# A change to a kernel

A Trainium2 kernel in Tile. Each change is traced through the code before it is run; then its result is given, and at the end why.

## The inputs

From the reference program:

~~~python
kernel_name = 'mk_conv_preact_d2_conv_nchw16_601811'
def setup_inputs(seed: int = 0):
    np.random.seed(seed)
    _w = jnp.asarray
    def _rec_inputs():
        import jax
        import jax.numpy as jnp
        _gk = jax.random.key(seed)
        x = -0.0003929 + 0.9999 * jax.random.normal(jax.random.fold_in(_gk, 1), (16, 16, 256, 256), jnp.float32)
        return x
    x = _rec_inputs()
    def _L0_conv_setup():
        import jax, jax.numpy as jnp
        import numpy as np
        K_SIZE = 3
        PAD = K_SIZE // 2
        def _diag_L(n, k):
            half = k // 2
            d = np.zeros(n, dtype=np.float32)
            d[:half] = 1.0
            d[n - half:] = 1.0
            if 2 * half < k:
                d[half] = 1.0
            return d
        def _circular_pad(w, H, W, k, p):
            w = jnp.roll(jnp.pad(jnp.flip(w, -1), ((0, 0), (0, 0), (0, 0), (0, W - k))), -p, axis=-1)
            w = jnp.roll(jnp.pad(jnp.flip(w, -2), ((0, 0), (0, 0), (0, H - k), (0, 0))), -p, axis=-2)
            return w
        key = jax.random.key(seed)
        kx, kw = jax.random.split(key)
        x = jax.random.normal(kx, (16, 16, 256, 256), dtype=jnp.float32)
        weight = jax.random.normal(kw, (16, 16, 3, 3), dtype=jnp.float32) * (2.0 / (16 * 9)) ** 0.5
        return {'x': x, 'weight': weight}
    _L0_conv_all = _L0_conv_setup()
    _L0_conv_in = {k: v for k, v in _L0_conv_all.items() if k in ('weight', )}
    del _L0_conv_all
    def _L1_conv_setup():
        import jax, jax.numpy as jnp
        import numpy as np
        TWO_PI = 2.0 * np.pi
        def _fftfreq(n, d):
            k = (jnp.arange(n) + n // 2) % n - n // 2
            return k.astype(jnp.float32) / (n * d)
        key = jax.random.key(seed)
        ks = jax.random.split(key, 7)
        B, Cin, Cout, Ny, Nx, M1, M2 = (16, 16, 16, 256, 256, 4, 4)
        scale = 1.0 / (Cin * Cout)
        def crand(k, shape):
            kr, ki = jax.random.split(k)
            return (scale * jax.random.uniform(kr, shape) + 1j * scale * jax.random.uniform(ki, shape)).astype(jnp.complex64)
        x = jax.random.normal(ks[0], (B, Cin, Ny, Nx), dtype=jnp.float32)
        ty = jnp.arange(Ny, dtype=jnp.float32).reshape(1, Ny)
        tx = jnp.arange(Nx, dtype=jnp.float32).reshape(1, Nx)
        weights_pole1 = crand(ks[1], (Cin, Cout, M1))
        weights_pole2 = crand(ks[2], (Cin, Cout, M2))
        weights_residue = crand(ks[3], (Cin, Cout, M1, M2))
        return {'x': x, 'ty': ty, 'tx': tx, 'weights_pole1': weights_pole1, 'weights_pole2': weights_pole2, 'weights_residue': weights_residue}
    _L1_conv_all = _L1_conv_setup()
    _L1_conv_in = {k: v for k, v in _L1_conv_all.items() if k in ('ty', 'tx', 'weights_pole1', 'weights_pole2', 'weights_residue', )}
    del _L1_conv_all
    return {
        "x": x,
        "L0_conv_weight": _L0_conv_in["weight"],
        "L1_conv_ty": _L1_conv_in["ty"],
        "L1_conv_tx": _L1_conv_in["tx"],
        "L1_conv_weights_pole1": _L1_conv_in["weights_pole1"],
        "L1_conv_weights_pole2": _L1_conv_in["weights_pole2"],
        "L1_conv_weights_residue": _L1_conv_in["weights_residue"],
    }
~~~

## The kernel

This version passes the check below. Parts that the changes do not touch are left out, as marked.

~~~python
from contextlib import ExitStack
import numpy as np
import concourse.bass as bass
import concourse.tile as tile
from concourse import mybir
from concourse._compat import with_exitstack
FP = mybir.dt.float32
AF = mybir.ActivationFunctionType
ALU = mybir.AluOpType
AX = mybir.AxisListType
PSUM = bass.MemoryType.PSUM
DRAM = bass.MemoryType.DRAM
B = 16
C = 16
N = 256
P = 128
PI = float(np.pi)
@with_exitstack
def conv_then_laplace_kernel(ctx: ExitStack, tc: tile.TileContext, a: dict, out: bass.AP):
    nc = tc.nc
    x = a["x"]
    cp = ctx.enter_context(tc.tile_pool(name="const", bufs=1))
    dp = ctx.enter_context(tc.tile_pool(name="scratch", bufs=1, space=DRAM))
    def const(name, shape, src=None):
        t = cp.tile(shape, FP, name=name, tag=name)
        nc.sync.dma_start(out=t, in_=a[name] if src is None else src)
        return t
# ... lines 28 to 30 left out
    o2 = cp.tile([P, B, 2, 16], FP, name="o2", tag="o2")
    proj = cp.tile([P, 2, B, 16, 2], FP, name="proj", tag="proj")
    jmat = cp.tile([P, 3, P], FP, name="jmat", tag="jmat")
    vD = [dp.tile([2, P, C, N], FP, name=f"vD{b}", tag=f"vD{b}") for b in range(B)]
    aD = dp.tile([P, 2 * C, N * B], FP, name="aD", tag="aD")
    yD = dp.tile([P, 2 * C, 4, 4, 16 * B], FP, name="yD", tag="yD")
    cD = dp.tile([P, 4, 8, N], FP, name="cD", tag="cD")
    hD = dp.tile([7, 2, C * C * 4], FP, name="hD", tag="hD")
    eD = [dp.tile([n, P, C, 2, P], FP, name=f"eD{n}", tag=f"eD{n}") for n in (2, 1)]
    def omega(o, k, d):
        nc.vector.tensor_scalar(o, k, d, 2.0 * PI, ALU.mult, ALU.mult)
    step = cp.tile([P, 2, 2], FP, name="step", tag="step")
    nc.sync.dma_start(out=step[:, 0], in_=a["ty"][:, 0:2].to_broadcast([P, 2]))
    nc.sync.dma_start(out=step[:, 1], in_=a["tx"][:, 0:2].to_broadcast([P, 2]))
    rd = cp.tile([P, 2], FP, name="rd", tag="rd")
    nc.vector.tensor_tensor(rd, step[:, :, 1], step[:, :, 0], ALU.subtract)
    nc.vector.tensor_scalar(rd, rd, float(N), None, ALU.mult)
    nc.vector.reciprocal(rd, rd)
    ptab = ExitStack()
    tp = ptab.enter_context(tc.tile_pool(name="tables", bufs=1))
    vmr = tp.tile([P, 2, B, C], FP, name="vmr", tag="vmr")
    tabE = tp.tile([P, C + 1, P], FP, name="tabE", tag="tabE")
    tabO = tp.tile([P, C + 1, P], FP, name="tabO", tag="tabO")
    hB = tp.tile([P, 2, C, P], FP, name="hB", tag="hB")
    coef = [tp.tile([P, C, 4, 4, 2], FP, name=f"coef{j}", tag=f"coef{j}") for j in range(2)]
# ... lines 56 to 58 left out
    wp = p1.enter_context(tc.tile_pool(name="conv_w", bufs=1))
    xp = p1.enter_context(tc.tile_pool(name="xt", bufs=5))
    vp = p1.enter_context(tc.tile_pool(name="vt", bufs=4))
    fp = p1.enter_context(tc.tile_pool(name="v_sums", bufs=2))
    jp = p1.enter_context(tc.tile_pool(name="junk", bufs=1))
    sp = p1.enter_context(tc.tile_pool(name="stats", bufs=2))
    sw = p1.enter_context(tc.tile_pool(name="setup", bufs=1))
    pc = p1.enter_context(tc.tile_pool(name="p_conv", bufs=6, space=PSUM))
    pst = p1.enter_context(tc.tile_pool(name="p_stat", bufs=1, space=PSUM))
    psu = p1.enter_context(tc.tile_pool(name="p_setup", bufs=1, space=PSUM))
    p1.enter_context(tc.manual_schedule())
    def load_x(b, h):
        t = xp.tile([P, 18, N + 2], FP, name="xt", tag="xt")
        nc.sync.dma_start(out=t, in_=x[b][:, 16 * h : 16 * h + 18])
        return t
    halves = {0: [load_x(0, 0)]}
    def load1(name, shape, pool=wp):
        t = pool.tile(shape, FP, name=name, tag=name)
        nc.sync.dma_start(out=t, in_=a[name])
        return t
    wband = load1("wband", [P, 2, 3, 32], tp)
    imask = load1("imask", [P, 2, 3, 32], tp)
    g128 = load1("g128", [P, P], tp)
    m16 = load1("m16", [P, C], tp)
    halves[0].append(load_x(0, 1))
    halves[1] = [load_x(1, h) for h in range(2)]
    nc.sync.dma_start(out=jmat, in_=a["jmat"])
    ones = tp.tile([P, P], FP, name="ones", tag="ones")
    nc.vector.memset(ones, 1.0)
    wsum = wp.tile([P, 4, 32], FP, name="wsum", tag="wsum")
    def sum_taps():
        nc.vector.tensor_reduce(wsum[:, 0], wband.rearrange("p h t m -> p m (h t)"), AX.X, ALU.add)
        nc.vector.tensor_scalar(wsum[:, 0], wsum[:, 0], 0.25, None, ALU.mult)
        for c in range(1, 4):
            nc.vector.tensor_copy(wsum[:, c], wsum[:, 0])
    def newton(sd, var, tmp):
        nc.vector.reciprocal(tmp, sd)
        nc.vector.tensor_tensor(tmp, tmp, var, ALU.mult)
        nc.vector.tensor_tensor(sd, sd, tmp, ALU.add)
        nc.vector.tensor_scalar(sd, sd, 0.5, None, ALU.mult)
    def x_stats(b):
        st = sp.tile([P, C, 6], FP, name="xst", tag="xst")
        def moments(j):
            r0 = 1 + 2 * (j % 8)
            nc.vector.bn_stats(st[:, j, :], halves[b][j // 8][:, r0 : r0 + 2, 1 : N + 1])
        for j in range(8):
            yield 38 - j, lambda: moments(j)
        for j in range(8, C):
            yield 33 - j // 2, lambda: moments(j)
        q = sp.tile([P, 12], FP, name="xq", tag="xq")
        mean, pvar, mu, d, e, var, sd, tmp, r, nb, bias = (q[:, j : j + 1] for j in range(11))
        yield 24, lambda: nc.vector.bn_aggr(q[:, 0:2], st)
        def spread(lhs, rhs):
            ps = pst.tile([P, 512], FP, name="ps_stat", tag="ps_stat")
            nc.tensor.matmul(ps[:, 0:1], lhsT=lhs, rhs=rhs, start=True, stop=True)
            return ps[:, 0:1]
        ps = []
        yield 18, lambda: ps.append(spread(g128, mean))
        def about_mean():
            nc.vector.tensor_copy(mu, ps[0])
            nc.vector.tensor_tensor(d, mean, mu, ALU.subtract)
            nc.vector.scalar_tensor_tensor(e, d, d, pvar, ALU.mult, ALU.add)
        yield 17, about_mean
        yield 14, lambda: ps.append(spread(g128, e))
        def root():
            nc.vector.tensor_scalar(var, ps[1], 1e-5, None, ALU.add)
            nc.scalar.activation(sd, var, AF.Sqrt)
        yield 12, root
        wc = sp.tile([P, 2, 3, 32], FP, name="wc", tag="wc")
        def conv_weights():
            newton(sd, var, tmp)
            nc.vector.reciprocal(r, sd)
            nc.vector.scalar_tensor_tensor(
                wc.rearrange("p h t m -> p (h t m)"),
                wband.rearrange("p h t m -> p (h t m)"),
                r,
                imask.rearrange("p h t m -> p (h t m)"),
                ALU.mult,
                ALU.add,
            )
            nc.vector.tensor_scalar(nb, mu, r, -1.0, ALU.mult, ALU.mult)
        yield 9, conv_weights
        yield 5, lambda: ps.append(spread(wsum.rearrange("p c m -> p (c m)"), nb))
        def biases():
            nc.vector.tensor_copy(bias, ps[2])
            nc.vector.tensor_scalar(shift[:, b : b + 1], mu, -1.0, None, ALU.mult)
            ready[b] = wc, bias
        yield 3, biases
    vst = tp.tile([P, B, 4, 6], FP, name="vst", tag="vst")
    sums = tp.tile([P, 2, B, 12], FP, name="sums", tag="sums")
    shift = tp.tile([P, B], FP, name="shift", tag="shift")
    def mirror(g, b, u, lo, hi):
        both = fp.tile([P, 2, 2, N], FP, name="vsum", tag="vsum")
        nc.vector.tensor_tensor(both, lo, hi, ALU.add)
        nc.vector.tensor_tensor(lo, lo, hi, ALU.subtract)
        folded.append((g + 3, b, u, (both, lo)))
    def conv(g):
        for c in range(4):
            for r in range(4):
                at = g if r < 2 else g - 3
                if not 0 <= at < 24 * B:
                    continue
                b, u, n = at // 24, at // 6 % 4, at % 6
                phase, tap = n // 3, n % 3
                if n == 0 and c == 0:
                    acc[r] = pc.tile([P, 2, N], FP, name="ps_conv", tag="ps_conv")
                q = 8 * (u % 2) + c + phase + (r < 2)
                rows = slice(32 * r, 32 * r + 32)
                nc.tensor.matmul(
                    acc[r][32 * c : 32 * c + 32],
                    lhsT=ready[b][0][rows, phase, tap],
                    rhs=halves[b][u // 2][rows, q : q + 5 : 4, 2 - tap : 2 - tap + N],
                    start=n == 0,
                    stop=n == 5,
                )
        for r in (0, 1) if g % 6 == 5 else (2, 3) if g % 6 == 2 else ():
            at = g if r < 2 else g - 3
            if not 0 <= at < 24 * B:
                continue
            b, u = at // 24, at // 6 % 4
            if r % 2 == 0:
                vt = vp.tile([P, 2, 2, N], FP, name="vt", tag="vt")
                acc["v", r // 2] = vt
            col = slice(3 * u + r - 1, 3 * u + r)
            by_sums = {"accum_out": sums[:, 0, b, col]} if r else {}
            nc.scalar.activation(vt[:, r % 2], acc[r], AF.Identity, bias=ready[b][1], **by_sums)
            if r == 0:
                later.append((g + 2, lambda b=b, u=u, v=vt[:, 0]: nc.vector.bn_stats(vst[:, b, u], v)))
            if r % 2 == 0:
                continue
            for k in (1,) if r == 1 else (2, 3):
                col = slice(3 * u + k - 1, 3 * u + k)
                junk = jp.tile([P, 2, N], FP, name="junk", tag="junk")
                nc.scalar.activation(
                    junk,
                    vt[:, k % 2],
                    AF.Square,
                    bias=shift[:, b : b + 1],
                    accum_out=sums[:, 1, b, col],
                )
            if r == 3:
                later.append((g + 2, lambda g=g, b=b, u=u, lo=acc["v", 0], hi=vt: mirror(g, b, u, lo, hi)))
        while later and (later[0][0] <= g or g >= 24 * B + 2):
            later.pop(0)[1]()
        if g % 24 == 4 and g >= 24:
            nc.vector.bn_aggr(ms[:, g // 24 - 1], vst[:, g // 24 - 1])
        while folded and (folded[0][0] <= g or g >= 24 * B + 2):
            _, b, u, tiles = folded.pop(0)
            for j, t in enumerate(tiles):
                for r in range(2):
                    y = 64 * r + 16 * u
                    nc.sync.dma_start(
                        out=vD[b][j, y : y + 16].rearrange("(t y) c x -> (y c) t x", t=2),
                        in_=t[:, r],
                    )
    ms = tp.tile([P, B, 2], FP, name="ms", tag="ms")
    vs = tp.tile([P, 6, B], FP, name="vs", tag="vs")
    vrhs = tp.tile([P, 2, B, C], FP, name="vrhs", tag="vrhs")
    def v_stats(b0, b1, bank):
        bs, nb = slice(b0, b1), b1 - b0
        n = 12.0 * 512
        m1, v1 = ms[:, bs, 0], ms[:, bs, 1]
        m2, v2, d, mean, mu, e = (vs[:, j, bs] for j in range(6))
        tt, ts, st = (
            nc.vector.tensor_tensor,
            nc.vector.tensor_scalar,
            nc.vector.scalar_tensor_tensor,
        )
        nc.vector.tensor_reduce(m2, sums[:, 0, bs], AX.X, ALU.add)
        nc.vector.tensor_reduce(v2, sums[:, 1, bs], AX.X, ALU.add)
        ts(m2, m2, 1 / n, None, ALU.mult)
        tt(d, m2, shift[:, bs], ALU.add)
        tt(d, d, d, ALU.mult)
        st(v2, v2, 1 / n, d, ALU.mult, ALU.subtract)
        st(mean, m2, 3.0, m1, ALU.mult, ALU.add)
        ts(mean, mean, 0.25, None, ALU.mult)
        yield
        ps = bank()[:, 0:nb]
        nc.tensor.matmul(ps, lhsT=g128, rhs=mean, start=True, stop=True)
        yield
        nc.vector.tensor_copy(mu, ps)
        for m, v in ((m1, v1), (m2, v2)):
            tt(d, m, mu, ALU.subtract)
            tt(d, d, d, ALU.mult)
            tt(v, v, d, ALU.add)
        st(e, v2, 3.0, v1, ALU.mult, ALU.add)
        ts(e, e, 0.25, None, ALU.mult)
        r = vrhs[:, :, bs]
        shape = [P, nb, C]
        for j, z in enumerate((mean, e)):
            tt(
                r[:, j],
                m16.unsqueeze(1).to_broadcast(shape),
                z.unsqueeze(2).to_broadcast(shape),
                ALU.mult,
            )
        yield
        ps = bank()[:, 0 : 2 * nb * C]
        nc.tensor.matmul(
            ps, lhsT=ones, rhs=r.rearrange("p s b c -> p s (b c)"), start=True, stop=True
        )
        yield
        pm, pv = (
            ps[:, nb * C * j : nb * C * (j + 1)].rearrange("p (b c) -> p b c", b=nb)
            for j in range(2)
        )
        var, sd = r[:, 0], r[:, 1]
        ts(var, pv, 1e-5, None, ALU.add)
        nc.scalar.activation(sd, var, AF.Sqrt)
        ts(vmr[:, 1, bs], pm, -4.0, None, ALU.mult)
        yield
        newton(sd, var, vmr[:, 0, bs])
        nc.vector.reciprocal(vmr[:, 0, bs], sd)
    def make_poles():
        pz = sw.tile([P, 64, 16], FP, name="s_pz", tag="s_pb")
# ... lines 274 to 276 left out
        yield
        tt, st = nc.vector.tensor_tensor, nc.vector.scalar_tensor_tensor
        top = sw.tile([P, 2], FP, name="s_top", tag="s_top")
        nc.vector.tensor_scalar(top, rd, 2.0 * PI * P, None, ALU.mult)
        tt(r2, re, re, ALU.mult)
        tt(t, im, im, ALU.mult)
        tt(m, r2, t, ALU.add)
        tt(sq, r2, t, ALU.subtract)
        st(nb, re, -2.0, im, ALU.mult, ALU.mult)
        for side in range(2):
            e = slice(8 * side, 8 * side + 8)
# ... lines 288 to 290 left out
        nc.vector.reciprocal(qi, qi)
        st(qr, re, -1.0, qi, ALU.mult, ALU.mult)
        tt(qi, qi, t, ALU.mult)
        nc.vector.tensor_scalar(im, im, -1.0, None, ALU.mult)
        yield
        nc.sync.dma_start(
            out=hD.rearrange("c s (p e) -> p (c s) e", e=8),
            in_=pz[:, 0:7].rearrange("p c (s e) -> p (c s) e", e=8),
        )
        yield
        yield
    def make_hat(side):
        hatT = wp.tile([P, 6 * N], FP, name="hatT", tag="hatT")
        hatT = hatT[:, 0 : 2 * N].rearrange("p (j e t) -> p j e t", j=2, e=2)
        nc.sync.dma_start(out=hatT, in_=a[f"hatT{side}"])
        om = sw.tile([P, 3], FP, name="s_kcol", tag="s_kcol")
        nc.sync.dma_start(out=om[:, 0:1], in_=a["kcol"])
        om1, om2, scale = (om[:, j : j + 1] for j in range(3))
        to = ((tabE[:, 1:], tabO[:, :C]), (hB[:, 0], hB[:, 1]))[side]
        n = C * C * 2
        for half in range(2):
            tags = "s_re0", "s_re1", "s_pb", "s_im0", "s_im1", "s_den0", "s_den1"
            tiles = [
                sw.tile([P, 2 * n if t == "s_pb" else n], FP, name=t, tag=t)[:, 0:n] for t in tags
            ]
            pr, npi, m, sq, nb, g, b2 = tiles
            at = slice(half * n, half * n + n)
            for j in range(5):
                nc.sync.dma_start(out=tiles[j], in_=hD[j, side, at].partition_broadcast(P))
            yield
            yield
            if half == 0:
                omega(om1, om1, rd[:, side : side + 1])
                nc.vector.tensor_tensor(om2, om1, om1, ALU.mult)
                nc.vector.tensor_scalar(scale, cols[:, 17:18], -1.0, 1.0, ALU.mult, ALU.add)
                nc.vector.tensor_tensor(scale, scale, om1, ALU.add)
                nc.vector.tensor_scalar(hatT[:, 1], hatT[:, 1], scale, None, ALU.mult)
            yield
            nc.scalar.activation(g, sq, AF.Square, bias=om2)
            nc.scalar.activation(b2, nb, AF.Square)
            yield
            nc.gpsimd.tensor_tensor(g, g, b2, ALU.add)
            yield
            nc.vector.reciprocal(g, g)
            yield
            for z in (pr, npi, nb):
                nc.gpsimd.tensor_tensor(z, z, g, ALU.mult)
            yield
            nc.vector.scalar_tensor_tensor(sq, sq, om2, g, ALU.add, ALU.mult)
            yield
            nc.vector.scalar_tensor_tensor(pr, m, om2, pr, ALU.add, ALU.mult)
            nc.vector.scalar_tensor_tensor(npi, m, om2, npi, ALU.subtract, ALU.mult)
            for j, z in ((5, sq), (6, nb)):
                nc.sync.dma_start(out=z[0:1], in_=hD[j, side, at].unsqueeze(0))
            yield
            yield
            for eo in range(2):
                hv = to[eo].rearrange("p i (m r) -> p i m r", r=2)[:, 8 * half : 8 * half + 8]
                for ri, parts in enumerate(((pr, sq), (npi, nb))):
                    ps = psu.tile([P, 512], FP, name="ps_setup", tag="ps_setup")
                    for j, src in enumerate(parts):
                        nc.tensor.matmul(
                            ps, lhsT=hatT[:, j, eo], rhs=src, start=j == 0, stop=j == 1
                        )
                    yield
                    nc.scalar.copy(hv[:, :, :, ri], ps.rearrange("p (i m) -> p i m", i=8))
                    yield
    def make_coef():
        rs = sw.tile([P, C, 4, 2], FP, name="s_rs", tag="s_th")
        nc.sync.dma_start(out=rs, in_=a["res_kq"])
        yield
        yield
        u = sw.tile([P, 4, C, 4], FP, name="s_u", tag="s_rn")
        m0, m1 = cols[:, 0:1], cols[:, 1:2]
        rr, ri = rs[:, :, :, 0], rs[:, :, :, 1]
        nc.vector.tensor_scalar(u[:, 0], rr, m0, None, ALU.mult)
        nc.vector.tensor_scalar(u[:, 1], ri, m0, None, ALU.mult)
        nc.vector.tensor_scalar(u[:, 2], ri, m1, None, ALU.mult)
        nc.vector.tensor_scalar(u[:, 3], rr, m1, None, ALU.mult)
        nc.vector.tensor_tensor(u[:, 0], u[:, 0], u[:, 2], ALU.subtract)
        nc.vector.tensor_tensor(u[:, 1], u[:, 1], u[:, 3], ALU.add)
        nc.vector.tensor_scalar(u[:, 2], u[:, 1], -1.0, None, ALU.mult)
        for k in range(4):
            mk = cols[:, 12 + k : 13 + k]
            for part, s, src in ((0, 0, 0), (0, 1, 2), (1, 0, 1), (1, 1, 0)):
                nc.vector.tensor_scalar(coef[part][:, :, k, :, s], u[:, src], mk, None, ALU.mult)
        yield
    def make_exps(which):
        pl = sw.tile([P, C, 2], FP, name="s_pl", tag="s_pl")
        nc.sync.dma_start(out=pl, in_=a[f"pole_e{which + 1}"])
        t = sw.tile([P, N], FP, name="s_t", tag="s_t")
        nc.sync.dma_start(out=t, in_=a[("ty", "tx")[which]].to_broadcast([P, N]))
        sign, phase, turns = (cols[:, 2 + 3 * which + j : 3 + 3 * which + j] for j in range(3))
        pim = sw.tile([P, C], FP, name="s_pim", tag="s_pim")
        nc.vector.tensor_scalar(pim, pl[:, :, 1], sign, None, ALU.mult)
        yield
        for q in range(8):
            th = sw.tile([P, 2, N], FP, name="s_th", tag="s_th")
            rn = sw.tile([P, 2, N], FP, name="s_rn", tag="s_rn")
            ex = sw.tile([P, 2, N], FP, name="s_ex", tag=f"s_ex{q % 2}")
            for j in range(2):
                i = 2 * q + j
                nc.gpsimd.tensor_scalar(th[:, j], t, pim[:, i : i + 1], None, ALU.mult)
                nc.scalar.activation(ex[:, j], t, AF.Exp, scale=pl[:, i, 0:1])
            nc.gpsimd.tensor_scalar(rn, th, 1.0 / (2 * PI), turns, ALU.mult, ALU.add)
            magic = 1.5 * 2.0**23
            nc.gpsimd.tensor_scalar(rn, rn, magic, None, ALU.add)
            nc.gpsimd.tensor_scalar(rn, rn, magic, None, ALU.subtract)
            yield
            c1 = 6.28125
            c2 = float(np.float32(1.93500518798828125e-3))
            c3 = 2 * np.pi - c1 - c2
            for c in (c1, c2, c3):
                nc.vector.scalar_tensor_tensor(th, rn, -float(c), th, ALU.mult, ALU.add)
            nc.vector.tensor_scalar(th, th, phase, 3.1415925, ALU.add, ALU.min)
            nc.vector.tensor_scalar(th, th, -3.1415925, None, ALU.max)
            yield
            nc.scalar.activation(th, th, AF.Sin)
            yield
            nc.gpsimd.tensor_tensor(th, th, ex, ALU.mult)
            for op, eo in ((ALU.add, 0), (ALU.subtract, 1)):
                nc.gpsimd.tensor_tensor(
                    ex[:, :, eo * P : eo * P + P], th[:, :, 0:P], th[:, :, N - 1 : P - 1 : -1], op
                )
            yield
            for o in range(2 - which):
                nc.sync.dma_start(
                    out=eD[which][o, :, 2 * q : 2 * q + 2].rearrange("p i e t -> p i (e t)"),
                    in_=ex,
                )
    def make_c():
        space = wp.tile([P, 6 * N], FP, name="s_space", tag="hatT")
        om = space[:, 0:N]
        rk = space[:, N : N + 128].rearrange("p (k q r) -> p k q r", k=C, q=4)
        pk = space[:, N + 128 : N + 160].rearrange("p (k r) -> p k r", k=C)
        t1 = space[:, N + 160 : N + 224].rearrange("p (k q) -> p k q", k=C)
        z = space[:, 2 * N : 2 * N + 64].rearrange("p (j k) -> p j k", j=4)
        rc = space[:, 3 * N : 4 * N].rearrange("p (s k q r) -> p s k q r", s=2, k=C, q=4)
        nc.sync.dma_start(out=pk, in_=a["pole1_ip"])
        nc.sync.dma_start(out=rk, in_=a["res_ip"])
        nc.sync.dma_start(out=om, in_=a["kslot"].to_broadcast([P, N]))
        yield
        yield
        omega(om, om, rd[:, 0:1])
# ... lines 435 to 437 left out
        nc.vector.tensor_scalar(t1, ri, m1, 0.5, ALU.mult, ALU.mult)
        nc.vector.tensor_scalar(rc[:, 0, :, :, 0], rr, m0, 0.5, ALU.mult, ALU.mult)
        nc.vector.tensor_tensor(rc[:, 0, :, :, 0], rc[:, 0, :, :, 0], t1, ALU.subtract)
        nc.vector.tensor_scalar(t1, rr, m1, 0.5, ALU.mult, ALU.mult)
        nc.vector.tensor_scalar(rc[:, 0, :, :, 1], ri, m0, 0.5, ALU.mult, ALU.mult)
        nc.vector.tensor_tensor(rc[:, 0, :, :, 1], rc[:, 0, :, :, 1], t1, ALU.add)
        nc.vector.tensor_copy(rc[:, 1, :, :, 0], rc[:, 0, :, :, 0])
        nc.vector.tensor_scalar(rc[:, 1, :, :, 1], rc[:, 0, :, :, 1], -1.0, None, ALU.mult)
        nm1 = sw.tile([P, 1], FP, name="s_nm1", tag="s_nm1")
        nc.vector.tensor_scalar(nm1, m1, -1.0, None, ALU.mult)
# ... lines 448 to 454 left out
        for k0 in range(0, C, 2):
            at = k0 // 2 % 2
            den = sw.tile([P, 2, N], FP, name="s_cden", tag=f"s_den{at}")
            num = sw.tile([P, 2, N], FP, name="s_num", tag=f"s_re{at}")
            for j in range(2):
                k = k0 + j
                nc.gpsimd.tensor_scalar(den[:, j], om, npi[:, k : k + 1], None, ALU.add)
                nc.gpsimd.tensor_tensor(den[:, j], den[:, j], den[:, j], ALU.mult)
                nc.gpsimd.tensor_scalar(den[:, j], den[:, j], pr2[:, k : k + 1], None, ALU.add)
                nc.gpsimd.tensor_scalar(num[:, j], om, nm1, s0[:, k : k + 1], ALU.mult, ALU.add)
            yield
            nc.vector.reciprocal(den, den)
            w = sw.tile([P, 2, 4, 2, 4, 8], FP, name="s_w", tag=f"s_im{at}")
            for odd in range(2):
                for st in range(2):
                    nc.gpsimd.tensor_tensor(
                        w[:, odd, :, st],
                        kmask.rearrange("p (a b) -> p a b", a=4)
                        .unsqueeze(3)
                        .to_broadcast([P, 4, 4, 8]),
                        rc[:, st, k0 + odd]
                        .rearrange("p a b -> p (a b)")
                        .unsqueeze(1)
# ... lines 478 to 482 left out
            yield
            nc.gpsimd.tensor_tensor(num, num, den, ALU.mult)
            yield
            yield
            c4 = sw.tile([P, 4, N], FP, name="s_c", tag="s_pb")
            for i0 in range(0, 4, 2):
                c = c4[:, i0 : i0 + 2]
                ps = psu.tile([P, 2, N], FP, name="ps_setup", tag="ps_setup")
                for ii in range(2):
                    for odd in range(2):
                        halves_of = num[:, odd].rearrange("p (h n) -> p h n", h=2)
                        for st in range(2):
                            at = 64 * odd + 32 * st
                            nc.tensor.matmul(
                                ps[at : at + 32, ii].rearrange("p (h n) -> p h n", h=2),
                                lhsT=w[:, odd, i0 + ii, st].rearrange("p i m -> p (i m)"),
                                rhs=halves_of[:, ::-1] if st else halves_of,
                                start=True,
                                stop=True,
# ... lines 502 to 510 left out
    def chain(*gens):
        for gen in gens:
            yield from gen
    ready, acc, later, folded = {}, {}, [], []
    for j, (_, piece) in enumerate(x_stats(0)):
        if j == 8:
# ... lines 517 to 519 left out
    for b in range(1, B):
        at_step.setdefault(max(0, 24 * b - 40), []).append((b, x_stats(b)))
    going = []
    tables = (
        (2, 0, chain(make_poles(), make_hat(0), make_hat(1), make_c())),
        (5, 1, chain(make_exps(0), make_exps(1), make_coef())),
    )
    early = v_stats(0, B - 4, lambda: pst.tile([P, 512], FP, name="ps_stat", tag="ps_stat"))
    for g in range(24 * B + 3):
        conv(g)
        if g > 24 * (B - 4) + 8 and g % 3 == 0:
            next(early, None)
        b, n = divmod(g, 24)
        if b + 2 < B and n == 3:
            halves[b + 2] = [load_x(b + 2, 0)]
        if b + 2 < B and n == 15:
            halves[b + 2].append(load_x(b + 2, 1))
        for b, gen in at_step.get(g, ()):
            going.append([b, gen, next(gen)])
        for it in list(going):
            while it[2] is not None and g >= 24 * it[0] - it[2][0]:
                it[2][1]()
                it[2] = next(it[1], None)
# ... lines 543 to 552 left out
    def pool(stage, name, bufs=1, **kw):
        return stage.enter_context(tc.tile_pool(name=name, bufs=bufs, reuse_waits="tile", **kw))
# ... lines 555 to 561 left out
    kp = pool(p1, "b_const")
    pa = pool(p1, "p_y", 3, space=PSUM)
    px = pool(p1, "p_x", 4, space=PSUM)
    pd = pool(p1, "p_d", space=PSUM)
    p1.enter_context(tc.manual_schedule())
    sgn = kp.tile([P, 2], FP, name="sgn", tag="sgn")
# ... lines 568 to 570 left out
    def load_v(i, b0, eng=nc.sync):
        s = sp.tile([P, 2, 4, N], FP, name="s", tag="s")
        for j in range(4):
            eng.dma_start(
                out=s[:, :, j], in_=vD[b0 + j][:, :, i, :].rearrange("h y x -> y h x")
            )
        return s
    def fold(i, b0, s):
        vf = f1.tile([P, 2, 2, 4, P], FP, name="vf", tag="vf")
        lo, hi = s[:, :, :, 0:P], s[:, :, :, N - 1 : P - 1 : -1]
        for j in range(4):
            nc.vector.scalar_tensor_tensor(
                vf[:, 0, 0, j], lo[:, 0, j], vmr[:, 1, b0 + j, i : i + 1], hi[:, 0, j], ALU.add, ALU.add
            )
        nc.vector.tensor_tensor(vf[:, 0, 1], lo[:, 1], hi[:, 1], ALU.add)
        vq = fp.tile([P, 2, 2, 4, 2, 64], FP, name="vq", tag="vq")
        def again(xo, eng):
            lo, hi = vf[:, xo, :, :, 0:64], vf[:, xo, :, :, P - 1 : 63 : -1]
            eng.tensor_tensor(vq[:, xo, :, :, 0], lo, hi, ALU.add)
            eng.tensor_tensor(vq[:, xo, :, :, 1], lo, hi, ALU.subtract)
        again(0, nc.vector)
        nc.vector.tensor_tensor(vf[:, 1], lo, hi, ALU.subtract)
        again(1, nc.gpsimd)
        return vq.rearrange("p e o b h x -> p e o b (h x)")
    def lines(i, b0, vf, t, j):
        for xo in range(2):
            ps = pa.tile([P, 512], FP, name="ps_y", tag="ps_y")
# ... lines 598 to 613 left out
            nc.scalar.activation(
                t[:, xo, j].rearrange("p l n -> p (l n)"),
                ps[:, 0:384],
                AF.Copy,
                scale=vmr[:, 0, b0 + j, i : i + 1],
            )
    def columns(i, b0, t, spec, psd):
# ... lines 621 to 631 left out
        for j in range(0, 4, 2):
            ps = [px.tile([P, 2, 2, P], FP, name="ps_x", tag="ps_x") for _ in range(2)]
            for h in range(2):
                rows = slice(64 * h, 64 * h + 64)
                for xo in range(2):
# ... lines 637 to 643 left out
                    )
            pairs.append((j, *(z.rearrange("p b t f -> p t f b") for z in ps)))
        lo, hi = slice(0, P), slice(P, N)
        st = nc.vector.scalar_tensor_tensor
        qs = []
        for j, even, odd in pairs:
            q = kpp.tile([P, 2, P, 2], FP, name="q", tag="q")
            nc.scalar.copy(q, odd)
            qs.append(q)
        for (j, even, odd), q in zip(pairs, qs):
            bs = slice(b0 + j, b0 + j + 2)
            st(spec[:, 0, lo, bs], q[:, 1], m, even[:, 0], ALU.mult, ALU.add)
            st(spec[:, 1, lo, bs], q[:, 0], m, even[:, 1], ALU.mult, ALU.subtract)
            st(spec[:, 0, hi, bs], even[:, 0], n, q[:, 1], ALU.mult, ALU.add)
            st(spec[:, 1, hi, bs], even[:, 1], n, q[:, 0], ALU.mult, ALU.subtract)
        return pairs, qs
    def first_slots(b0, spec, pairs, qs):
        flat = spec.rearrange("p r f b -> p (r f) b")
        for (j, even, odd), q in zip(pairs, qs):
            bs = slice(b0 + j, b0 + j + 2)
            nc.vector.tensor_copy(flat[:, 0:385:384, bs], even[:, :, 0])
            nc.gpsimd.tensor_tensor(
                flat[:, 256:127:-128, bs],
                q[:, :, 0],
                sgn.unsqueeze(2).to_broadcast([P, 2, 2]),
                ALU.mult,
            )
    def project(i, psd):
        for part in range(2):
            cf = coef[part][:, i].rearrange("p k q s -> p (k q s)")
            cf = cf.unsqueeze(1).to_broadcast([P, B, 32])
            ac = proj[:, part].rearrange("p b m s -> p b (m s)")
            if i == 0:
                nc.vector.tensor_tensor(ac, psd, cf, ALU.mult)
            else:
                pr = prp.tile([P, B, 32], FP, name="pr", tag="pr")
                nc.vector.tensor_tensor(pr, psd, cf, ALU.mult)
                nc.gpsimd.tensor_tensor(ac, ac, pr, ALU.add)
    units = [(i, b0) for i in range(C) for b0 in range(0, B, 4)]
    loaded = {u: load_v(*units[u], nc.scalar) for u in range(3)}
    vq = fold(*units[0], loaded.pop(0))
    nc.vector.bn_aggr(ms[:, B - 1], vst[:, B - 1])
    rest = v_stats(B - 4, B, lambda: pa.tile([P, 512], FP, name="ps_y", tag="ps_y"))
    last = None
    for u in range(len(units) + 1):
        at = units[u] if u < len(units) else None
        if at is not None:
            now = vq
            t = lp.tile([P, 2, 4, 3, P], FP, name="t", tag="t")
# ... lines 693 to 700 left out
        if last is not None:
            i, b0 = last[:2]
            if b0 == 0:
                spec = ap.tile([P, 2, N, B], FP, name="spec", tag="spec")
                psd = pd.tile([P, B, 32], FP, name="psd", tag="psd")
# ... lines 706 to 729 left out
    up = pool(p2, "uv")
    wp = pool(p2, "w", 2)
    g1 = pool(p2, "sg1")
    pg = pool(p2, "p_s", 4, space=PSUM)
    pm = pool(p2, "p_mix", 4, space=PSUM)
    def new_sg(g):
        return (g0, g1)[g % 2].tile([P, N, 2 * C], FP, name="sg", tag="sg")
    abd = [
        (a0, a1)[j // 2].tile([P, 4, 4, 16, B], FP, name=f"abd{j}", tag=f"abd{j}")
        for j in range(4)
    ]
    ct = tp.tile([P, 4, 8, N], FP, name="ct", tag="ct")
    nc.sync.dma_start(out=ct, in_=cD)
    p2k = kp.tile([P, 32, 2], FP, name="p2k", tag="p2k")
    nc.sync.dma_start(out=p2k, in_=a["pole2_k"])
    omg = kp.tile([P, 33, 4], FP, name="kgrp", tag="kgrp")
    nc.sync.dma_start(out=omg, in_=a["kgrp"])
    omega(omg, omg, rd[:, 1:2])
    mcol = kp.tile([P, 9], FP, name="mcol", tag="mcol")
# ... lines 749 to 752 left out
    prU = kp.tile([P, 4, 32], FP, name="prU", tag="prU")
    pims = kp.tile([P, 32], FP, name="pims", tag="pims")
# ... lines 755 to 758 left out
    def weights(g):
        shape = [P, 32, 4]
        u = up.tile([P, 4, 32, 4], FP, name="u", tag="u")
        w, den, e, f = (u[:, j] for j in range(4))
        pr2, pre, pim = (prU[:, j].unsqueeze(2).to_broadcast(shape) for j in range(3))
        nc.vector.tensor_tensor(
            w,
            omg[:, g].unsqueeze(1).to_broadcast(shape),
            pims.unsqueeze(2).to_broadcast(shape),
            ALU.subtract,
        )
        nc.vector.tensor_tensor(den, w, w, ALU.mult)
# ... lines 771 to 773 left out
        nc.vector.scalar_tensor_tensor(e, w, m1, pre, ALU.mult, ALU.add)
        nc.vector.scalar_tensor_tensor(f, w, nm0, pim, ALU.mult, ALU.add)
        yield
        v = up.tile([P, 32, 2, 2, 4], FP, name="v", tag="v")
# ... lines 778 to 781 left out
        wt = wp.tile([P, 4, 8, 2, 32], FP, name="w", tag="w")
        full = [P, 64, 4, 8]
        nc.gpsimd.tensor_tensor(
            wt.rearrange("p a k o (i m) -> p (a k o) i m", i=4),
            v.rearrange("p a o r s -> p (a o) (r s)").unsqueeze(2).to_broadcast(full),
# ... lines 787 to 790 left out
    def at_once(steps):
        while True:
            try:
                next(steps)
            except StopIteration as e:
                return e.value
    def sums(kk, w):
        ps = [pg.tile([P, 2, N], FP, name="ps_s", tag="ps_s") for _ in range(2)]
# ... lines 799 to 810 left out
    def first_sums():
        wt, w128 = at_once(weights(0)), at_once(weights(32))
        sg = new_sg(0)
        other = up.tile([P, 2, 2 * C], FP, name="other", tag="other")
# ... lines 815 to 823 left out
        for h in range(2):
            o, d = sg[:, P * h], other[:, h]
            nc.vector.tensor_tensor(d, d, o, ALU.subtract)
            nc.vector.scalar_tensor_tensor(o, d, fixrow, o, ALU.mult, ALU.add)
        return sg
    def finish_projections():
        accs = up.tile([P, 2, B, 16], FP, name="accs", tag="u")
        nc.vector.tensor_tensor(accs, proj[:, :, :, :, 0], proj[:, :, :, :, 1], ALU.add)
        for ro in range(2):
            ps = pm.tile([P, B, 16], FP, name="ps_o", tag="ps_mix")
            nc.tensor.matmul(ps, lhsT=jmat[:, 0], rhs=accs[:, ro], start=True, stop=False)
            nc.tensor.matmul(ps, lhsT=jmat[:, 2 - ro], rhs=accs[:, 1 - ro], start=False, stop=True)
            nc.vector.tensor_copy(o2[:, :, ro], ps)
    def load(g, jq):
        for s in range(4):
            nc.sync.dma_start(
                out=abd[jq][s::4, s].rearrange("r c j b -> r c (j b)"),
                in_=aD[4 * g + s].rearrange("r (c h n) -> r c h n", c=4, h=4)[:, :, jq],
            )
    def mix(n, sg, yt):
        ps = pm.tile([P, 4, 2, 4, B], FP, name="ps_mix", tag="ps_mix")
# ... lines 845 to 860 left out
    def store(g, jq, yt):
        for c in range(4):
            nc.sync.dma_start(
                out=yD[4 * g : 4 * g + 4, :, c, jq].rearrange("s k n -> k s n"),
                in_=yt[32 * c : 32 * c + 32, c % 2].rearrange("p (s b) j -> p s (b j)", s=4),
            )
    def unmix_first():
        z2 = yp.tile([P, 2, 4, 256], FP, name="z2", tag="yt")
        z, t = z2[:, 0], z2[:, 1]
        at = yD[0]
# ... lines 871 to 873 left out
        lo, hi = z[:, 0:2], z[:, 2:4]
# ... lines 875 to 890 left out
    for g in range(32):
# ... lines 892 to 894 left out
        for n in range(4):
# ... lines 896 to 898 left out
            yt = yp.tile([P, 2, 4 * B, 16], FP, name="yt", tag="yt")
# ... lines 900 to 936 left out
    et = ep.tile([P, C, 2, P], FP, name="et", tag="et")
    turned = eD[0].rearrange("o p k e t -> (o p) k e t")
    inv = kp.tile([P, 5, P], FP, name="inv", tag="inv")
# ... lines 940 to 943 left out
    def load_images(yk, b0, rows, eng):
        at = slice(16 * b0, 16 * b0 + 64)
        eng.dma_start(
            out=yk[rows].rearrange("p r h c b j -> p (r h c) (b j)")[:, :, at],
            in_=yD[rows, 0:2].rearrange("p r c h n -> p (r c h) n")[:, :, at],
        )
    def load_tables(k, eng=nc.gpsimd):
        eng.dma_start(out=et[:, k], in_=eD[1][0, :, k])
        ey = eyp.tile([P, 4, 2, P], FP, name="ey", tag="ey")
        for j in range(4):
            eng.dma_start(out=ey[:, j], in_=turned[P - 32 * j : 2 * P - 32 * j, k])
        return ey
    def load_quarter(k, n, yk):
        r, h = divmod(n, 2)
        nc.sync.dma_start(
            out=yk[:, r, h].rearrange("p c b j -> p (c b j)"),
            in_=yD[:, 2 * k + r, 2 * h : 2 * h + 2].rearrange("p c h n -> p (c h n)"),
        )
    def load_v(k, b0):
        vl = vp.tile([P, 2, 4, N], FP, name="vl", tag="vl")
        for j in range(4):
            nc.sync.dma_start(
                out=vl[:, :, j], in_=vD[b0 + j][:, :, k, :].rearrange("h y x -> y h x")
            )
        return vl
    def combine(b0, yk):
        bs = slice(b0, b0 + 4)
        u = up.tile([P, 4, 4, P], FP, name="u", tag="ud")
# ... lines 972 to 986 left out
    def transient_x(k, b0):
        ps_h = [pf.tile([P, 2, N], FP, name="ps_h", tag="ps_f")[:, 0] for _ in range(4)]
# ... lines 989 to 999 left out
        hs = hsp.tile([P, 4, N], FP, name="hs", tag="hs")
# ... lines 1001 to 1003 left out
    def along_x(u):
        ps = pp.tile([P, 4, P], FP, name="ps_p", tag="ps_p")
        for n, (at, tab) in enumerate(((0, cx), (3, sx), (1, nsx), (2, cx))):
            nc.tensor.matmul(ps[:, at], lhsT=u[:, n], rhs=tab, start=True, stop=True)
        pt = hp.tile([P, 2, N], FP, name="pt", tag="pt")
        nc.scalar.copy(pt, ps.rearrange("p (e n) x -> p e (n x)", e=2))
        return pt
    def along_y(ey, hs, pt, r):
        ps = pf.tile([P, 2, N], FP, name="ps_f", tag="ps_f")
        for e, tab in ((0, cosY), (1, sinY)):
            nc.tensor.matmul(ps[:, e], lhsT=tab, rhs=pt[:, e], start=True, stop=False)
            nc.tensor.matmul(ps[:, e], lhsT=ey[:, e], rhs=hs, start=False, stop=True)
        q = qp.tile([P, 2, P], FP, name="q", tag="q")
        nc.scalar.copy(q, ps[:, :, P:N])
        nc.vector.tensor_tensor(r[:, :, 0:P], ps[:, :, 0:P], q, ALU.add)
        nc.vector.tensor_tensor(r[:, :, N - 1 : P - 1 : -1], ps[:, :, 0:P], q, ALU.subtract)
    def put_out(k, b0, r, vl):
        nc.vector.scalar_tensor_tensor(r, vl, 0.5, r, ALU.mult, ALU.add)
        ol = op.tile([P, 2, 4, N], FP, name="ol", tag="ol")
        nc.vector.tensor_tensor(ol[:, 0], r[:, 0], r[:, 1], ALU.add)
        nc.vector.tensor_tensor(ol[:, 1], r[:, 0], r[:, 1], ALU.subtract)
        for h in range(2):
            nc.sync.dma_start(
                out=out[k, b0 : b0 + 4, h].rearrange("b y x -> y b x"), in_=ol[:, h]
            )
    units = [(k, b0) for k in range(C) for b0 in range(0, B, 4)]
    yk = y0.tile([P, 2, 2, 8, B, 16], FP, name="yk", tag="yk")
# ... lines 1031 to 1037 left out
    def load_ahead(n):
        nonlocal y_next
        k, quarter = n // 4 + 1, n % 4
        if k < C:
            if quarter == 0:
                y_next = (y0, y1)[k % 2].tile([P, 2, 2, 8, B, 16], FP, name="yk", tag="yk")
            load_quarter(k, quarter, y_next)
# ... lines 1045 to 1047 left out
    for n, (k, b0) in enumerate(units):
# ... lines 1049 to 1060 left out
        r = rp.tile([P, 2, 4, N], FP, name="r", tag="r")
# ... lines 1062 to 1094 left out
    th = 2 * np.pi * (np.outer(j, j) % N) / N
# ... lines 1096 to 1100 left out
    lo, hi = t[..., :64], t[..., :63:-1]
# ... lines 1102 to 1122 left out
    st = p // 32 % 2
# ... lines 1124 to 1142 left out
    same = p[:, None] // 2 == p[None] // 2
# ... lines 1144 to 1165 left out
    def pairs(z):
        z = np.ascontiguousarray(z)
        return z.view(np.float32).reshape(z.shape + (2,))
    p1, p2, rs = (
        pairs(np.asarray(z))
        for z in (L1_conv_weights_pole1, L1_conv_weights_pole2, L1_conv_weights_residue)
    )
# ... lines 1173 to 1183 left out
def kernel(**inputs):
# ... lines 1185 to 1188 left out
    for name, v in {**_laid_out(**inputs), **_constants()}.items():
        arrays[f"in_{name}"] = v
        args[name] = nc.dram_tensor(f"in_{name}", v.shape, mybir.dt.from_np(v.dtype), kind="ExternalInput").ap()
    out = nc.dram_tensor("out_y", (C, B, 2, P, N), FP, kind="ExternalOutput").ap()
# ... lines 1193 to 1198 left out
~~~

## The check

Each version is built for the chip and then run in the instruction-level simulator with its race detector on. The run must end, and the outputs must be finite and agree with the reference within bounds. A version can fail by a data race, a semaphore race, a deadlock, NaN or inf, wrong values, a read of memory that it has not written, or a refusal by the build. The simulator fills memory that was never written with NaN and refuses most reads of bytes that still belong to an earlier tile. Tile gives a tile its slot at its first write; tiles of one tag take their slots in the order in which the code first writes them, while other ready work may be reordered; a deadlock over slots is found when the kernel is built.

## Change 1, to the kernel above

~~~diff
--- before.py
+++ after.py
@@ -104,26 +104,26 @@
         for j in range(8):
             yield 38 - j, lambda: moments(j)
         for j in range(8, C):
-            yield 33 - j // 2, lambda: moments(j)
+            yield 30 - j // 2, lambda: moments(j)
         q = sp.tile([P, 12], FP, name="xq", tag="xq")
         mean, pvar, mu, d, e, var, sd, tmp, r, nb, bias = (q[:, j : j + 1] for j in range(11))
-        yield 24, lambda: nc.vector.bn_aggr(q[:, 0:2], st)
+        yield 22, lambda: nc.vector.bn_aggr(q[:, 0:2], st)
         def spread(lhs, rhs):
             ps = pst.tile([P, 512], FP, name="ps_stat", tag="ps_stat")
             nc.tensor.matmul(ps[:, 0:1], lhsT=lhs, rhs=rhs, start=True, stop=True)
             return ps[:, 0:1]
         ps = []
-        yield 18, lambda: ps.append(spread(g128, mean))
+        yield 17, lambda: ps.append(spread(g128, mean))
         def about_mean():
             nc.vector.tensor_copy(mu, ps[0])
             nc.vector.tensor_tensor(d, mean, mu, ALU.subtract)
             nc.vector.scalar_tensor_tensor(e, d, d, pvar, ALU.mult, ALU.add)
-        yield 17, about_mean
-        yield 14, lambda: ps.append(spread(g128, e))
+        yield 16, about_mean
+        yield 13, lambda: ps.append(spread(g128, e))
         def root():
             nc.vector.tensor_scalar(var, ps[1], 1e-5, None, ALU.add)
             nc.scalar.activation(sd, var, AF.Sqrt)
-        yield 12, root
+        yield 11, root
         wc = sp.tile([P, 2, 3, 32], FP, name="wc", tag="wc")
         def conv_weights():
             newton(sd, var, tmp)
@@ -137,7 +137,7 @@
                 ALU.add,
             )
             nc.vector.tensor_scalar(nb, mu, r, -1.0, ALU.mult, ALU.mult)
-        yield 9, conv_weights
+        yield 8, conv_weights
         yield 5, lambda: ps.append(spread(wsum.rearrange("p c m -> p (c m)"), nb))
         def biases():
             nc.vector.tensor_copy(bias, ps[2])
@@ -151,7 +151,7 @@
         both = fp.tile([P, 2, 2, N], FP, name="vsum", tag="vsum")
         nc.vector.tensor_tensor(both, lo, hi, ALU.add)
         nc.vector.tensor_tensor(lo, lo, hi, ALU.subtract)
-        folded.append((g + 3, b, u, (both, lo)))
+        folded.append((g + 5, b, u, (both, lo)))
     def conv(g):
         for c in range(4):
             for r in range(4):
@@ -197,7 +197,7 @@
                     accum_out=sums[:, 1, b, col],
                 )
             if r == 3:
-                later.append((g + 2, lambda g=g, b=b, u=u, lo=acc["v", 0], hi=vt: mirror(g, b, u, lo, hi)))
+                later.append((g + 3, lambda g=g, b=b, u=u, lo=acc["v", 0], hi=vt: mirror(g, b, u, lo, hi)))
         while later and (later[0][0] <= g or g >= 24 * B + 2):
             later.pop(0)[1]()
         if g % 24 == 4 and g >= 24:
@@ -300,7 +300,7 @@
         yield
         yield
     def make_hat(side):
-        hatT = wp.tile([P, 6 * N], FP, name="hatT", tag="hatT")
+        hatT = wp.tile([P, 4 * N], FP, name="hatT", tag="hatT")
         hatT = hatT[:, 0 : 2 * N].rearrange("p (j e t) -> p j e t", j=2, e=2)
         nc.sync.dma_start(out=hatT, in_=a[f"hatT{side}"])
         om = sw.tile([P, 3], FP, name="s_kcol", tag="s_kcol")
@@ -356,7 +356,7 @@
                     nc.scalar.copy(hv[:, :, :, ri], ps.rearrange("p (i m) -> p i m", i=8))
                     yield
     def make_coef():
-        rs = sw.tile([P, C, 4, 2], FP, name="s_rs", tag="s_th")
+        rs = sw.tile([P, C, 4, 2], FP, name="s_rs", tag="s_th0")
         nc.sync.dma_start(out=rs, in_=a["res_kq"])
         yield
         yield
@@ -384,48 +384,62 @@
         pim = sw.tile([P, C], FP, name="s_pim", tag="s_pim")
         nc.vector.tensor_scalar(pim, pl[:, :, 1], sign, None, ALU.mult)
         yield
-        for q in range(8):
-            th = sw.tile([P, 2, N], FP, name="s_th", tag="s_th")
-            rn = sw.tile([P, 2, N], FP, name="s_rn", tag="s_rn")
-            ex = sw.tile([P, 2, N], FP, name="s_ex", tag=f"s_ex{q % 2}")
-            for j in range(2):
-                i = 2 * q + j
-                nc.gpsimd.tensor_scalar(th[:, j], t, pim[:, i : i + 1], None, ALU.mult)
-                nc.scalar.activation(ex[:, j], t, AF.Exp, scale=pl[:, i, 0:1])
-            nc.gpsimd.tensor_scalar(rn, th, 1.0 / (2 * PI), turns, ALU.mult, ALU.add)
-            magic = 1.5 * 2.0**23
-            nc.gpsimd.tensor_scalar(rn, rn, magic, None, ALU.add)
-            nc.gpsimd.tensor_scalar(rn, rn, magic, None, ALU.subtract)
-            yield
-            c1 = 6.28125
-            c2 = float(np.float32(1.93500518798828125e-3))
-            c3 = 2 * np.pi - c1 - c2
-            for c in (c1, c2, c3):
-                nc.vector.scalar_tensor_tensor(th, rn, -float(c), th, ALU.mult, ALU.add)
-            nc.vector.tensor_scalar(th, th, phase, 3.1415925, ALU.add, ALU.min)
-            nc.vector.tensor_scalar(th, th, -3.1415925, None, ALU.max)
-            yield
-            nc.scalar.activation(th, th, AF.Sin)
-            yield
-            nc.gpsimd.tensor_tensor(th, th, ex, ALU.mult)
-            for op, eo in ((ALU.add, 0), (ALU.subtract, 1)):
-                nc.gpsimd.tensor_tensor(
-                    ex[:, :, eo * P : eo * P + P], th[:, :, 0:P], th[:, :, N - 1 : P - 1 : -1], op
-                )
-            yield
-            for o in range(2 - which):
-                nc.sync.dma_start(
-                    out=eD[which][o, :, 2 * q : 2 * q + 2].rearrange("p i e t -> p i (e t)"),
-                    in_=ex,
-                )
+        magic = 1.5 * 2.0**23
+        c1 = 6.28125
+        c2 = float(np.float32(1.93500518798828125e-3))
+        c3 = 2 * np.pi - c1 - c2
+        for q0 in range(0, 8, 2):
+            ths, exs = ([], [])
+            for q in (q0, q0 + 1):
+                th = sw.tile([P, 2, N], FP, name="s_th", tag=f"s_th{q % 2}")
+                rn = sw.tile([P, 2, N], FP, name="s_rn", tag="s_rn")
+                ths.append(th)
+                for j in range(2):
+                    nc.gpsimd.tensor_scalar(
+                        th[:, j], t, pim[:, 2 * q + j : 2 * q + j + 1], None, ALU.mult
+                    )
+                nc.gpsimd.tensor_scalar(rn, th, 1.0 / (2 * PI), turns, ALU.mult, ALU.add)
+                nc.gpsimd.tensor_scalar(rn, rn, magic, None, ALU.add)
+                nc.gpsimd.tensor_scalar(rn, rn, magic, None, ALU.subtract)
+                if q == q0:
+                    for z in (q0, q0 + 1):
+                        ex = sw.tile([P, 2, N], FP, name="s_ex", tag=f"s_ex{z % 2}")
+                        exs.append(ex)
+                        for j in range(2):
+                            i = 2 * z + j
+                            nc.scalar.activation(ex[:, j], t, AF.Exp, scale=pl[:, i, 0:1])
+                yield
+                for c in (c1, c2, c3):
+                    nc.vector.scalar_tensor_tensor(th, rn, -float(c), th, ALU.mult, ALU.add)
+                nc.vector.tensor_scalar(th, th, phase, 3.1415925, ALU.add, ALU.min)
+                nc.vector.tensor_scalar(th, th, -3.1415925, None, ALU.max)
+                yield
+            for th in ths:
+                nc.scalar.activation(th, th, AF.Sin)
+            yield
+            for q, th, ex in zip((q0, q0 + 1), ths, exs):
+                nc.gpsimd.tensor_tensor(th, th, ex, ALU.mult)
+                for op, eo in ((ALU.add, 0), (ALU.subtract, 1)):
+                    nc.gpsimd.tensor_tensor(
+                        ex[:, :, eo * P : eo * P + P],
+                        th[:, :, 0:P],
+                        th[:, :, N - 1 : P - 1 : -1],
+                        op,
+                    )
+                yield
+                for o in range(2 - which):
+                    nc.sync.dma_start(
+                        out=eD[which][o, :, 2 * q : 2 * q + 2].rearrange("p i e t -> p i (e t)"),
+                        in_=ex,
+                    )
     def make_c():
-        space = wp.tile([P, 6 * N], FP, name="s_space", tag="hatT")
+        space = wp.tile([P, 4 * N], FP, name="s_space", tag="hatT")
         om = space[:, 0:N]
         rk = space[:, N : N + 128].rearrange("p (k q r) -> p k q r", k=C, q=4)
         pk = space[:, N + 128 : N + 160].rearrange("p (k r) -> p k r", k=C)
         t1 = space[:, N + 160 : N + 224].rearrange("p (k q) -> p k q", k=C)
-        z = space[:, 2 * N : 2 * N + 64].rearrange("p (j k) -> p j k", j=4)
-        rc = space[:, 3 * N : 4 * N].rearrange("p (s k q r) -> p s k q r", s=2, k=C, q=4)
+        z = space[:, 3 * N : 3 * N + 64].rearrange("p (j k) -> p j k", j=4)
+        rc = space[:, 2 * N : 3 * N].rearrange("p (s k q r) -> p s k q r", s=2, k=C, q=4)
         nc.sync.dma_start(out=pk, in_=a["pole1_ip"])
         nc.sync.dma_start(out=rk, in_=a["res_ip"])
         nc.sync.dma_start(out=om, in_=a["kslot"].to_broadcast([P, N]))
@@ -527,7 +541,7 @@
     early = v_stats(0, B - 4, lambda: pst.tile([P, 512], FP, name="ps_stat", tag="ps_stat"))
     for g in range(24 * B + 3):
         conv(g)
-        if g > 24 * (B - 4) + 8 and g % 3 == 0:
+        if g > 24 * (B - 4) + 8 and g % 12 == 0:
             next(early, None)
         b, n = divmod(g, 24)
         if b + 2 < B and n == 3:
~~~

### Trace

**Step 1. The hunks.**
- `x_stats`: the lead counts before step 24*b shrink: second-half moments to `30 - j // 2`, then 22, 17, 16, 13, 11, 8; 5 and 3 stay. Touches tags `xst`, `xq`, `wc` (2 slots each) and the PSUM tag `ps_stat` in `pst` (bufs=1).
- `mirror`: the store of folded sums is due at g+5, not g+3. Tags `vsum` (2), `vt` (4).
- `conv`: `mirror` is due at g+3, not g+2.
- `make_hat`, `make_c`: the `hatT` tag goes from 6N to 4N floats; `z` moves to 3N and `rc` to 2N.
- `make_coef`: `s_rs` takes tag `s_th0`.
- `make_exps`: q runs in pairs, with tags `s_th0`/`s_th1`, one `s_rn`, and `s_ex0`/`s_ex1`.
- Main loop: `next(early, None)` runs when `g % 12 == 0`, not `g % 3 == 0`.

**Step 2. Order of the x_stats leads.** Moments j=0..7 have leads 38..31. For j=8..15, `30 - j // 2` gives 26, 26, 25, 25, 24, 24, 23, 23. Then come 22, 17, 16, 13, 11, 8, 5, 3. Do the moments find their input issued? `halves[b]` gets its second half at n==15 of image b-2, step 24b-33, and the first read of it is at 24b-26. The load is traced first, so the read depends on it. Closed.

**Step 3. The xq and wc slots.** Image b reuses the `xq` tile of b-2. The last use there is `bias=ready[b][1]` on rows r=2,3, at step 24(b-1)+2. `bn_aggr(q[:, 0:2], st)` now falls at 24b-22, the same step, after `conv(g)` in the code. It waits on a ScalarE read already queued. `wc` is first written at 24b-8, after the last matmul of b-2. `biases` stays at 24b-3, before `conv` at 24b. Closed.

**Step 4. mirror and the stores.** Let G be a step with G%6==2. `lo` is allocated at G-3 and `hi` at G. The mirror is due at G+3. Its captured g is G, so the store is due at G+5. The `vt` allocations are G-3, G, G+3, G+6, G+9; the fifth comes after the store at G+5, the last use of `lo`. The `vsum` written at G+3 is stored at G+5, and the next one is at G+9 in another slot. Does the in-place `lo - hi` spoil a reader? `bn_stats` of `vt[:, 0]` is due at G-1, and the squares are issued at G-3 and G, all earlier in the code. Due times in `later` run G-1, G+3, G+5, so the list stays ordered. At the end, G=386, the clause `g >= 24 * B + 2` drains `later` and then `folded`. Closed.

**Step 5. hatT.** `make_hat` uses 0:2N of 4N. In `make_c`, `om` is 0:N, `rk`, `pk` and `t1` end at N+224, `rc` is 2*16*4*2 = 256 floats at 2N:3N, and `z` is 3N to 3N+64. Nothing printed overlaps or passes 4N. Part of `make_c` is left out and cannot be checked. The tag shrinks by 2 KiB per partition and the extra `s_th` tile adds 2 KiB, so the space is unchanged.

**Step 6. make_exps.** For q0=0: `th` goes to `s_th0`, and `rn` is written by GpSimd and consumed by VectorE after the yield. Then q=1 writes `s_th1` and a new `rn`, traced after the last reader of the old one. Both `ex` tiles are written during q==q0 and kept in `exs`. Sin runs on both, GpSimd multiplies and folds each, and each is stored to its own `2 * q : 2 * q + 2` slice. For q0=2 and q0=6, `ex` waits for stores already traced. `zip` keeps q, `th` and `ex` together. The Exp scale index is 2z+j and the phase index 2q+j, both as before. The GpSimd operands are all in SBUF. For `make_coef`, `s_rs` needs 128 floats in a 512-float slot whose earlier readers are already traced. Closed.

**Step 7. When the early steps run.** The condition is g > 24*12+8 = 296 with g%12==0: 300, 312, 324, 336, 348, 360, 372, 384. `v_stats` has five yields, so six segments, and 360 finishes it. Inputs for images 0..11: the last `sums` write is at G=290 and the last `bn_aggr` at 292, both before 300. The count is sufficient.

**Step 8. The bank across the wider gap.** `early` draws its PSUM tile from `pst.tile(... tag="ps_stat")`, the same single slot as `spread`. Does an x_stats tile fall between an early matmul and its read?
- g=312: segment 2, `nc.tensor.matmul(ps, lhsT=g128, rhs=mean, ...)`. `x_stats(13)` ended at 309, so this tile M takes the slot.
- g=324: segment 3, `nc.vector.tensor_copy(mu, ps)`, the only read of M.
- `x_stats(14)` has base 336: `spread(g128, mean)` at 319, `about_mean` at 320, `spread(g128, e)` at 323, root at 325.

The matmul at 319 is the first write of a new `ps_stat` tile, so it needs M's release, which depends on the VectorE copy from 324.

**Step 9. Can VectorE reach that copy?** At 320 the queue receives `nc.vector.tensor_copy(mu, ps[0])`, reading the result of the matmul of 319. The section is under `tc.manual_schedule()`, taken here as issuing each engine's work in code order. The Trainium skill, in "PSUM — Partial Sum Buffer", states that VectorE's queue is strict FIFO, so the copy of 324 cannot pass the one of 320. The cycle: TensorE 319 waits for VectorE 324, which is behind VectorE 320, which waits for TensorE 319.

**Step 10. Why the former spacing had no such cycle.** Early steps fell at 297, 300, 303, 306, 309, 312. The matmul at 300 waited for the root of image 13, also at 300 and needing only the matmul of 298. Its read came at 303. The second matmul at 306 was read at 309. `spread` of image 13 at 307 waited for that read, while `biases` at 309 came after it, since `next(early, None)` stands before the `going` loop. VectorE work between 307 and 309 depends only on work issued before that spread. Tiles overlapped in the code, but no VectorE consumer of a blocked tile stood ahead of the releasing read. Step 9 differs exactly there.

**Step 11. The second early matmul.** It is at 336, read at 348. `x_stats(15)`, base 360, spreads at 343 and reads at 344. The same cycle would occur again.

**Step 12. Forecast.** Steps 2 to 7 close for the printed lines. The fault met first is the circular wait on the one `ps_stat` slot around g=312 to 324, set by trace order and independent of timing. Slot deadlocks are found at build, so a deadlock report is expected. The remaining doubt is whether the manual schedule could move the ready copy of 324 ahead of the blocked one.

Verdict before the run: it deadlocks (chance of passing: 7 in 100).

### Result

The version deadlocked.

~~~text
DeadlockException: Deadlock detected!
Tile ps_stat_8083 (needed by I-8084, InstMatmult from kernel.py::113) is waiting for a slot of tag 'ps_stat' (without tag= or offset=, a tile's tag is its name) of pool 'p_stat' (bufs=1); all of that tag's slots are held by ps_stat_7911.
If the tiles on a line above must be live at the same time, raise bufs= for their tag or give some of them another tag.
  line 1207, in kernel: with tile.TileContext(nc) as tc:
~~~

## Trying a fix

Steps 8 and 9 found it: I-8084, at line 113, is `spread`'s matmul of step 319 wanting ps_stat_8083, while ps_stat_7911 is the early tile of 312. Step 11's pair repeats it. Each early matmul and read must fit between `biases` and the next first spread.

~~~diff
--- before.py
+++ after.py
@@ -542,5 +542,5 @@
     for g in range(24 * B + 3):
         conv(g)
-        if g > 24 * (B - 4) + 8 and g % 12 == 0:
+        if g > 24 * (B - 4) + 4 and g % 24 in (0, 6):
             next(early, None)
         b, n = divmod(g, 24)
~~~

Early segments fall at 294, 312, 318, 336, 342 and 360. Matmuls 312 and 336 follow `biases` at 309 and 333; their reads at 318 and 342 precede spreads at 319 and 343. Segment one still follows the sums of 290 and the `bn_aggr` of 292. No space is added. The doubt left is the left-out setup lines, where a reused `s_th` tag or an overlap in `space` could show a hidden fault. Chance of passing: 88 in 100.

The patched version passed the check.

The run confirms that the two early tiles, held 312 to 318 and 336 to 342, end the circular wait; no run was on a chip. The patch cures the fault and gives up only the even spacing of 12 steps: the gaps are now 18 and 6. "must fit between `biases` and the next first spread" is too strict: a matmul and read between the root at 325 and the spread at 331 would also do.

## Why change 1 failed

The rule that decides: a pool with one slot lets a new `ps_stat` tile be written only after the last read of the tile before it (code and message), and VectorE's queue is strict FIFO (the skill page that step 9 names), filled here in code order. Before the change, the early tile written at 306 was read at 309, ahead of `biases` in the same step, so no consumer of the blocked spread at 307 preceded the release.

On a chip. The build stops while the instructions are being ordered, so no program exists and nothing reaches a chip.

The trace in hindsight. Steps 8 and 9 decided it, and recounted they hold.

The result settles the doubt left in step 12: the ready copy of 324 was not moved ahead of the blocked one. Step 11's second cycle was not shown by a run of its own; the patched version lacks it, since its second tile is written at 336 and read at 342, before the spread at 343. Step 5 left the unprinted lines of `make_c` open; the patched version keeps that layout and passes the check. Step 9 took the code order under `tc.manual_schedule()` as an assumption, which the message fits.

To carry over. When a change respaces the steps of a generator that shares a one-slot PSUM tag with another, list the write and last read of each tile by step, and look at each other user's write that falls between the two. Under `tc.manual_schedule()`, ahead of that last read, its in-order engine must hold no work that needs the blocked write, or that needs anything queued behind the blocked write on the writing engine.
